# A change to a kernel

A Trainium2 kernel in Tile. Each change is traced through the code before it is run; then its result is given, and at the end why.

## The inputs

The reference program's inputs, by name, type and shape:

~~~text
L0_attn_u: float32 [8, 512, 256]
L0_attn_in_proj_w: float32 [1552, 256]
L0_attn_conv_w: float32 [1024, 1, 4]
L0_attn_conv_b: float32 [1024]
L0_attn_dt_bias: float32 [8]
L0_attn_A_log: float32 [8]
L0_attn_D: float32 [8]
L0_attn_fc_D_w: float32 [8, 512]
L0_attn_norm_w: float32 [512]
L0_attn_out_proj_w: float32 [256, 512]
L0_ffn_Wr: float32 [256, 8]
L0_ffn_br: float32 [8]
L0_ffn_W1: float32 [8, 256, 1024]
L0_ffn_b1: float32 [8, 1024]
L0_ffn_W2: float32 [8, 1024, 256]
L0_ffn_b2: float32 [8, 256]
L1_attn_Wq: float32 [256, 256]
L1_attn_Wk: float32 [256, 256]
L1_attn_Wv: float32 [256, 256]
L1_attn_Wo: float32 [256, 256]
L1_attn_W_down_kv: float32 [256, 64]
L1_attn_W_up_k: float32 [64, 256]
L1_attn_W_up_v: float32 [64, 256]
L1_ffn_router_w: float32 [8, 256]
L1_ffn_router_b: float32 [8]
L1_ffn_experts_inter: float32 [7, 256, 1024]
L1_ffn_experts_out: float32 [7, 1024, 256]
~~~

## The kernel

This version passes the check below. Parts that the changes do not touch are left out, as marked.

~~~python
from contextlib import ExitStack
import concourse.bass as bass
import concourse.tile as tile
from concourse import mybir
from concourse._compat import with_exitstack
from concourse.masks import make_identity
FP = mybir.dt.float32
I32 = mybir.dt.int32
AF = mybir.ActivationFunctionType
ALU = mybir.AluOpType
AX = mybir.AxisListType
PSUM = bass.MemoryType.PSUM
DRAM = bass.MemoryType.DRAM
P = 128
B, S, DM = 8, 512, 256
NT = B * S
NTILE = NT // P
TPB = S // P
KC = DM // P
EPS = 1e-5
DI, NH, HD, DS = 512, 8, 64, 128
HC = DI // P
NXBC = 8
NE, FF = 8, 1024
FC = FF // P
NBLK = (NT + NE * (P - 1)) // P
CAP = NT // NE
NE1 = NE - 1
NSLOT1 = NE1 * CAP
HALF = CAP // 2
AH, AD, DL = 16, 16, 64
VW = AH * (AD + 1) + 16
CLAMP = 10000.0
DECAY = 0.01 * 0.01
def bc(ap, axis, shape):
    return ap.unsqueeze(axis).to_broadcast(shape)
@with_exitstack
def tile_kernel(ctx: ExitStack, tc: tile.TileContext, t, out: bass.AP):
    nc = tc.nc
    V, A, G, T, Y = nc.vector, nc.scalar, nc.gpsimd, nc.tensor, nc.sync
    const = ctx.enter_context(tc.tile_pool(name="const", bufs=1))
    res = ctx.enter_context(tc.tile_pool(name="res", bufs=1))
    dram = ctx.enter_context(tc.tile_pool(name="dram", bufs=1, space=DRAM))
    def ctile(name, shape, dtype=FP, pool=None):
        return (pool or const).tile(shape, dtype, name=name, tag=name)
    def load(name, shape, pool=None):
        w = ctile("w_" + name, shape, pool=pool)
        Y.dma_start(out=w, in_=t[name])
        return w
    ident = ctile("ident", [P, P])
    make_identity(nc, ident)
    ones = ctile("ones", [P, P])
    G.memset(ones, 1.0)
    def triangle(name, op, cm, step):
        m = ctile(name, [P, P])
        G.affine_select(out=m, in_=ones, pattern=[[step, P]], compare_op=op, fill=0.0, base=0, channel_multiplier=cm)
        return m
# ... lines 58 to 62 left out
    G.iota(pidx, pattern=[[0, 1]], base=0, channel_multiplier=1, allow_small_or_imprecise_dtypes=True)
    iota_e = ctile("iota_e", [P, NE])
    G.iota(iota_e, pattern=[[1, NE]], base=-NE, channel_multiplier=0, allow_small_or_imprecise_dtypes=True)
    iota_t = ctile("iota_t", [P, NTILE])
    G.iota(iota_t, pattern=[[P, NTILE]], base=0, channel_multiplier=0, allow_small_or_imprecise_dtypes=True)
    iota_b = ctile("iota_b", [P, NBLK])
    G.iota(iota_b, pattern=[[1, NBLK]], base=0, channel_multiplier=0, allow_small_or_imprecise_dtypes=True)
    zero = ctile("zero", [P, DM])
    G.memset(zero, 0.0)
    x_sb = res.tile([P, NTILE, DM], FP, name="x_sb", tag="x_sb")
    xnT = res.tile([P, KC, NT], FP, name="xnT", tag="xnT")
    xd0 = dram.tile([NBLK * P, DM], FP, name="xd0", tag="xd0")
    yd0 = dram.tile([NBLK * P, DM], FP, name="yd0", tag="yd0")
    xd1 = dram.tile([NSLOT1, DM], FP, name="xd1", tag="xd1")
    yd1 = dram.tile([NSLOT1 + 1, DM], FP, name="yd1", tag="yd1")
    for b in range(B):
# ... lines 79 to 81 left out
        )
    def clear(dst, rows):
        n = rows // P
        A.dma_start(out=dst.rearrange("(p r) d -> p r d", p=P), in_=bc(zero, 1, [P, n, DM]))
    clear(xd0, NBLK * P)
    clear(xd1, NSLOT1)
    A.dma_start(out=yd1[NSLOT1 : NSLOT1 + 1, :], in_=zero[0:1, :])
    def norm_and_project(xn, w_proj, n_proj, proj, pool, psum):
        for b in range(B):
            mv = pool.tile([P, TPB, 2], FP, name="mv", tag="mv")
            for c in range(TPB):
                st = pool.tile([P, 6], FP, name="st", tag="st", bufs=4)
                V.bn_stats(st, x_sb[:, b * TPB + c, :])
                V.bn_aggr(mv[:, c, :], st)
            ve = pool.tile([P, TPB], FP, name="ve", tag="ve")
# ... lines 97 to 103 left out
            for k in range(KC):
                tp = psum.tile([P, S], FP, name="tp", tag="tp", bufs=3)
# ... lines 106 to 108 left out
            pp = psum.tile([P, TPB, n_proj], FP, name="pp", tag="pp", bufs=2)
# ... lines 110 to 116 left out
    def rsqrt(pool, v, shape):
        sq = pool.tile(shape, FP, name="rq_s", tag="rq_s")
        A.activation(sq, v, AF.Sqrt)
        r = pool.tile(shape, FP, name="rq_r", tag="rq_r")
        V.reciprocal(r, sq)
        h = pool.tile(shape, FP, name="rq_h", tag="rq_h")
        V.tensor_tensor(h, r, r, ALU.mult)
        V.tensor_tensor(h, h, v, ALU.mult)
        V.tensor_scalar(h, h, -0.5, 1.5, ALU.mult, ALU.add)
        V.tensor_tensor(r, r, h, ALU.mult)
        return r
    E3 = [P, NTILE, NE]
    def softmax_experts(pool, logits, bias):
        pr = pool.tile(E3, FP, name="pr", tag="pr")
        V.tensor_tensor(pr, logits, bc(bias, 1, E3), ALU.add)
        m = pool.tile([P, NTILE], FP, name="sm_m", tag="sm_m")
        V.tensor_reduce(m, pr, AX.X, ALU.max)
        V.tensor_tensor(pr, pr, bc(m, 2, E3), ALU.subtract)
        A.activation(pr, pr, AF.Exp)
        V.tensor_reduce(m, pr, AX.X, ALU.add)
        V.reciprocal(m, m)
        V.tensor_tensor(pr, pr, bc(m, 2, E3), ALU.mult)
        return pr
    def first_max(pool, pr, tag):
        m = pool.tile([P, NTILE], FP, name="fm_m" + tag, tag="fm_m" + tag)
        V.tensor_reduce(m, pr, AX.X, ALU.max)
        oh = pool.tile(E3, FP, name="fm_o" + tag, tag="fm_o" + tag)
        V.tensor_tensor(oh, pr, bc(m, 2, E3), ALU.is_equal)
        V.tensor_tensor(oh, oh, bc(iota_e, 1, E3), ALU.mult)
        i = pool.tile([P, NTILE], FP, name="fm_i" + tag, tag="fm_i" + tag)
        V.tensor_reduce(i, oh, AX.X, ALU.min)
        V.tensor_tensor(oh, bc(i, 2, E3), bc(iota_e, 1, E3), ALU.is_equal)
        return m, oh
    def ranks(pool, psum, mask):
        flat = mask.rearrange("p t e -> p (t e)")
        pre = psum.tile([P, NTILE * NE], FP, name="pre", tag="pp", bufs=2)
        T.matmul(pre, row_lt, flat, start=True, stop=True)
        tot = psum.tile([P, NTILE * NE], FP, name="tot", tag="pp", bufs=2)
        T.matmul(tot, ones, flat, start=True, stop=True)
        total = pool.tile(E3, FP, name="rk_t", tag="rk_t")
# ... lines 157 to 159 left out
        while sh < NTILE:
            nxt = pool.tile(E3, FP, name="rk_c", tag="rk_c", bufs=2)
# ... lines 162 to 165 left out
        rank = pool.tile(E3, FP, name="rk_r", tag="rk_r")
        V.tensor_tensor(rank, cum, total, ALU.subtract)
        V.tensor_tensor(rank, rank, pre.rearrange("p (t e) -> p t e", e=NE), ALU.add)
        n = pool.tile([P, NE], FP, name="rk_n", tag="rk_n")
        V.tensor_copy(n, cum[:, NTILE - 1, :])
        return rank, n
    def slots_of(pool, oh, where, tag):
        pick = pool.tile(E3, FP, name="so_p", tag="so_p")
        V.tensor_tensor(pick, oh, where, ALU.mult)
        s = pool.tile([P, NTILE], FP, name="so_s" + tag, tag="so_s" + tag)
        V.tensor_reduce(s, pick, AX.X, ALU.add)
        return s
    l0 = ctx.enter_context(ExitStack())
    l0c = l0.enter_context(tc.tile_pool(name="l0c", bufs=1))
# ... lines 180 to 194 left out
    sel = l0c.tile([NH, HC, P], FP, name="sel", tag="sel")
# ... lines 196 to 204 left out
    dt = l0c.tile(D3, FP, name="dt", tag="dt")
    da = l0c.tile(D3, FP, name="da", tag="da")
    gate = l0c.tile([P, NTILE], FP, name="gate", tag="gate")
    slot0 = l0c.tile([P, NTILE], I32, name="slot0", tag="slot0")
    w_idx = l0c.tile([P, NBLK], I32, name="w_idx", tag="w_idx")
    blk_oh = l0c.tile([NE, NBLK], FP, name="blk_oh", tag="blk_oh")
    xs = ctx.enter_context(ExitStack())
    xn = xs.enter_context(tc.tile_pool(name="x0", bufs=1, side="right")).tile(
        [P, NTILE, DM], FP, name="xn0", tag="xn0"
    )
    with tc.tile_pool(name="r0", bufs=2) as pool, tc.tile_pool(name="r0b", bufs=1) as big, tc.tile_pool(
        name="r0p", bufs=2, space=PSUM
    ) as psum:
        proj = big.tile([P, NTILE, 2 * NH + NE], FP, name="proj0", tag="proj0")
# ... lines 219 to 223 left out
        over = big.tile([P, NE, NTILE], FP, name="over", tag="over")
        V.tensor_tensor(over, bc(n, 2, [P, NE, NTILE]), bc(iota_t, 1, [P, NE, NTILE]), ALU.is_gt)
        nb = big.tile([P, NE], FP, name="nb", tag="nb")
        V.tensor_reduce(nb, over, AX.X, ALU.add)
        end = big.tile([P, NE], FP, name="end", tag="end")
# ... lines 229 to 231 left out
        first = big.tile([P, NE], FP, name="first", tag="first")
# ... lines 233 to 237 left out
        past = big.tile(B3, FP, name="past", tag="past")
        V.tensor_tensor(past, bc(end[:, : NE - 1], 1, B3), bc(iota_b, 2, B3), ALU.is_le)
        be = big.tile([P, NBLK], FP, name="be", tag="be")
# ... lines 241 to 249 left out
        v = big.tile(D3, FP, name="sp_v", tag="sp_v")
        V.tensor_tensor(v, proj[:, :, : 2 * NH], bc(dt_bias, 1, D3), ALU.add)
        u = big.tile(D3, FP, name="sp_u", tag="sp_u")
        A.activation(u, v, AF.Abs)
        A.activation(u, u, AF.Exp, scale=-1.0)
        z = big.tile(D3, FP, name="sp_z", tag="sp_z")
# ... lines 256 to 258 left out
        z2 = big.tile(D3, FP, name="sp_z2", tag="sp_z2")
# ... lines 260 to 269 left out
        ea = big.tile([P, 2 * NH], FP, name="ea", tag="ea")
# ... lines 271 to 273 left out
    with tc.tile_pool(name="m1", bufs=1) as p1, tc.tile_pool(name="m2", bufs=2) as p2, tc.tile_pool(
        name="mp", bufs=1, space=PSUM
    ) as psum, ExitStack() as es:
        def bank(name, shape):
            return psum.tile(shape, FP, name=name, tag="bank", bufs=4)
        def banks(name, shape):
            return psum.tile(shape, FP, name=name, tag="banks", bufs=2)
        def expert_block(j):
            xd = e2.tile([P, DM], FP, name="xd", tag="xd")
            Y.dma_start(out=xd, in_=xd0[j * P : (j + 1) * P, :])
            gat = dict(in_offset=bass.IndirectOffsetOnAxis(ap=w_idx[:, j : j + 1], axis=0), out_offset=None)
            w1 = e2.tile([P, KC * FF], FP, name="w1", tag="w1")
            G.indirect_dma_start(out=w1, in_=t["w1"], bounds_check=NE * P - 1, oob_is_err=False, **gat)
            w2 = e1.tile([P, FC * DM], FP, name="w2", tag="w2")
            G.indirect_dma_start(out=w2, in_=t["w2"], bounds_check=NE * P - 1, oob_is_err=False, **gat)
            b1 = e2.tile([P, FC], FP, name="b1", tag="b1")
            G.indirect_dma_start(out=b1, in_=t["b1"], bounds_check=NE * P - 1, oob_is_err=False, **gat)
            ohb = e2.tile([NE, P], FP, name="ohb", tag="ohb")
# ... lines 292 to 295 left out
            xdT = e2.tile([P, DM], FP, name="xdT", tag="xdT")
            A.copy(xdT, tp)
            hp = banks("h_ps", [P, FC, P])
            hT = e1.tile([P, FC, P], FP, name="hT", tag="hT")
# ... lines 300 to 314 left out
            yo = e2.tile([P, DM], FP, name="yo", tag="yo")
            A.copy(yo, yp)
            Y.dma_start(out=yd0[j * P : (j + 1) * P, :], in_=yo)
        def scan_chunk(c, d, b, xc, x_tok, b_tok, st, yT, step):
# ... lines 319 to 325 left out
            HP = [P, NH, HD]
            au = p1.tile(H3, FP, name="au", tag="au")
# ... lines 328 to 334 left out
            mt = p2.tile(H3, FP, name="mt", tag="mt")
# ... lines 336 to 338 left out
            cbm = p2.tile([P, P], FP, name="cbm", tag="cbm")
            V.tensor_tensor(cbm, cb, msk, ALU.mult)
            V.tensor_tensor(mt, mt, bc(cbm, 1, H3), ALU.mult)
            xdt = p2.tile([P, DI], FP, name="xdt", tag="xdt")
# ... lines 343 to 357 left out
            if not first:
                ar = p1.tile([P, NH, HD], FP, name="ar", tag="ar")
# ... lines 360 to 366 left out
                ex = p2.tile([P, HC, P], FP, name="ex", tag="ex")
# ... lines 368 to 373 left out
            if not last:
# ... lines 375 to 377 left out
                dec = p2.tile([P, 2, NH], FP, name="dec", tag="dec")
                A.activation(dec, dp, AF.Exp)
                xdd = p1.tile([P, DI], FP, name="xdd", tag="xdd")
# ... lines 381 to 392 left out
        def state_space(b):
            toks = slice(b * S, (b + 1) * S)
            zs = p1.tile([P, HC, S], FP, name="zs", tag="zs")
            xc = p1.tile([P, NXBC, S], FP, name="xc", tag="xc")
            for o in range(HC + NXBC):
# ... lines 398 to 406 left out
                cv = p2.tile([P, S], FP, name="cv", tag="cv")
# ... lines 408 to 413 left out
            x_tok = p1.tile([P, TPB, DI], FP, name="x_tok", tag="x_tok")
            b_tok = p1.tile([P, TPB, 2, P], FP, name="b_tok", tag="b_tok")
# ... lines 416 to 425 left out
            yT = p1.tile([P, HC, S], FP, name="yT", tag="yT")
# ... lines 427 to 429 left out
            fd = p1.tile([NH, S], FP, name="fd", tag="fd")
# ... lines 431 to 439 left out
            st = [p1.tile([P, DI], FP, name=f"st{d}", tag=f"st{d}") for d in range(2)]
# ... lines 441 to 452 left out
            ms = p2.tile([P, TPB], FP, name="ms", tag="ms")
# ... lines 454 to 461 left out
        done = 0
        for b in range(B):
            state_space(b)
            if b == 0:
                xs.close()
                e1 = es.enter_context(tc.tile_pool(name="e1", bufs=1, side="right"))
                e2 = es.enter_context(tc.tile_pool(name="e2", bufs=2, side="right"))
# ... lines 469 to 474 left out
            for i in range(NTILE - TPB if b == B - 1 else 0, NTILE if b == B - 1 else NTILE - TPB):
                yg = e2.tile([P, DM], FP, name="yg", tag="xd")
# ... lines 477 to 484 left out
    l1c = ctx.enter_context(tc.tile_pool(name="l1c", bufs=1))
    w_r = load("w_r", [P, KC, NE], l1c)
    rb = load("rb", [P, NE], l1c)
# ... lines 488 to 493 left out
    Y.dma_start(out=hv[:DL, :, :AD], in_=t["w_uv"])
    G.memset(hv[DL : DL + 1, :, AD : AD + 1], 1.0)
    NBAND = 2 * S - P
    band = l1c.tile([P, NBAND], FP, name="band", tag="band")
    G.iota(band, pattern=[[1, NBAND]], base=P - S, channel_multiplier=-1, allow_small_or_imprecise_dtypes=True)
    A.activation(band, band, AF.Abs)
    A.activation(band, band, AF.Exp, scale=-DECAY)
    slot1 = [l1c.tile([P, NTILE], I32, name=f"slot1{k}", tag=f"slot1{k}") for k in range(2)]
    wsel = [l1c.tile([P, NTILE], FP, name=f"wsel{k}", tag=f"wsel{k}") for k in range(2)]
    xn = xs.enter_context(tc.tile_pool(name="x1", bufs=1, side="right")).tile(
        [P, NTILE, DM], FP, name="xn1", tag="xn1"
    )
    with tc.tile_pool(name="r1", bufs=2) as pool, tc.tile_pool(name="r1b", bufs=1) as big, tc.tile_pool(
        name="r1p", bufs=2, space=PSUM
    ) as psum:
        proj = big.tile([P, NTILE, NE], FP, name="proj1", tag="proj1")
# ... lines 510 to 512 left out
        rest = big.tile(E3, FP, name="rest", tag="rest")
# ... lines 514 to 516 left out
        mask = big.tile(E3, FP, name="mask", tag="mask")
        for m, oh in ((m1, oh1), (m2, oh2)):
            pos = big.tile([P, NTILE], FP, name="pos", tag="pos")
# ... lines 520 to 522 left out
        rank, _ = ranks(big, psum, mask)
        noop = big.tile([P, NTILE], FP, name="noop", tag="noop")
        V.tensor_tensor(noop, pr[:, :, NE1], mask[:, :, NE1], ALU.mult)
        valid = big.tile(E3, FP, name="valid", tag="valid")
        V.tensor_scalar(valid, rank, float(CAP), None, ALU.is_lt)
        G.memset(valid[:, :, NE1 : NE1 + 1], 0.0)
        base = big.tile([P, NE], FP, name="base", tag="base")
        V.tensor_scalar(base, iota_e, float(CAP), float(NE * CAP - NSLOT1), ALU.mult, ALU.add)
        V.tensor_tensor(rank, rank, bc(base, 1, E3), ALU.add)
        for k, (m, oh) in enumerate(((m1, oh1), (m2, oh2))):
            V.tensor_tensor(oh, oh, valid, ALU.mult)
            sl = slots_of(big, oh, rank, "k")
            V.tensor_scalar(sl, sl, float(NSLOT1), None, ALU.add)
            V.tensor_copy(slot1[k], sl)
            V.tensor_copy(wsel[k], slots_of(big, oh, pr, "w"))
        for i in range(NTILE):
            xi = x_sb[:, i, :]
            V.scalar_tensor_tensor(xi, xn[:, i, :], noop[:, i : i + 1], xi, ALU.mult, ALU.add)
            for k in range(2):
                G.indirect_dma_start(
                    out=xd1, out_offset=bass.IndirectOffsetOnAxis(ap=slot1[k][:, i : i + 1], axis=0),
                    in_=xn[:, i, :], in_offset=None, bounds_check=NSLOT1 - 1, oob_is_err=False,
                )
    with tc.tile_pool(name="a1", bufs=1) as p1, tc.tile_pool(name="a2", bufs=2) as p2, tc.tile_pool(
        name="ap", bufs=1, space=PSUM
    ) as psum, ExitStack() as es:
        def bank(name, shape):
            return psum.tile(shape, FP, name=name, tag="bank", bufs=1)
        w_kv = p1.tile([P, KC, DL], FP, name="w_kv", tag="w_kv")
        w_kt = p2.tile([P, KC, DM], FP, name="w_kt", tag="qT", bufs=6)
        Y.dma_start(out=w_kt, in_=t["w_kt"])
        w_vt = p2.tile([P, KC, DM], FP, name="w_vt", tag="kT", bufs=6)
        Y.dma_start(out=w_vt, in_=t["w_vt"])
        w_dn = p1.tile([P, KC, DL], FP, name="w_dn", tag="w_dn")
        Y.dma_start(out=w_dn, in_=t["w_dn"])
        V.tensor_tensor(w_kt, w_kt, w_vt, ALU.add)
        for k in range(KC):
            wp = bank("wp", [P, DL])
            for o in range(KC):
                T.matmul(wp, w_kt[:, o, k * P : (k + 1) * P], w_dn[:, o, :], start=(o == 0), stop=(o == KC - 1))
            V.tensor_copy(w_kv[:, k, :], wp)
        def expert(e):
            w1 = e1.tile([P, KC, FF], FP, name="e_w1", tag="e_w1")
            Y.dma_start(out=w1, in_=t["ei"][e])
            w2 = e1.tile([P, FC, DM], FP, name="e_w2", tag="e_w2")
            Y.dma_start(out=w2, in_=t["eo"][e])
            for half in range(2):
                at = slice(e * CAP + half * HALF, e * CAP + (half + 1) * HALF)
                xd = e2.tile([P, 2, DM], FP, name="e_xd", tag="e_rows")
                Y.dma_start(out=xd, in_=xd1[at, :].rearrange("(c p) d -> p c d", p=P))
                xdT = e1.tile([P, KC, HALF], FP, name="e_xdT", tag="e_xdT")
                tp = bank("e_tp", [P, KC, HALF])
                for k in range(KC):
                    for c in range(2):
                        T.transpose(tp[:, k, c * P : (c + 1) * P], xd[:, c, k * P : (k + 1) * P], ident)
                A.copy(xdT, tp)
                yield
                hT = e1.tile([P, FC, HALF], FP, name="e_hT", tag="e_hT")
                for f in range(FC):
                    hp = bank("e_hp", [P, HALF])
                    for k in range(KC):
                        T.matmul(hp, w1[:, k, f * P : (f + 1) * P], xdT[:, k, :], start=(k == 0), stop=(k == KC - 1))
                    A.activation(hT[:, f, :], hp, AF.Relu)
                    yield
                yo = e2.tile([P, 2, DM], FP, name="e_yo", tag="e_rows")
                for c in range(2):
                    yp = bank("e_yp", [P, DM])
                    for f in range(FC):
                        T.matmul(yp, hT[:, f, c * P : (c + 1) * P], w2[:, f, :], start=(f == 0), stop=(f == FC - 1))
                        if f % 2 == 1 and f < FC - 1:
                            yield
                    A.copy(yo[:, c, :], yp)
                    yield
                Y.dma_start(out=yd1[at, :].rearrange("(c p) d -> p c d", p=P), in_=yo)
        def project(b, got):
            toks = slice(b * S, (b + 1) * S)
            lp = bank("lp", [DL, S])
            for k in range(KC):
                T.matmul(lp, w_kv[:, k, :], xnT[:, k, toks], start=(k == 0), stop=(k == KC - 1))
            lat = p1.tile([DL + 1, S], FP, name="lat", tag="lat")
            G.memset(lat[DL : DL + 1, :], 1.0)
            A.copy(lat[:DL, :], lp)
            yield
            for n in ("q", "k"):
                flat = p1.tile([P, KC, S], FP, name=n + "c", tag="qkc")
                for o in range(KC):
                    ps = bank(n + "p", [P, S])
                    if n == "q":
                        for k in range(KC):
                            T.matmul(
                                ps, w_q[:, k, o * P : (o + 1) * P], xnT[:, k, toks],
                                start=(k == 0), stop=(k == KC - 1),
                            )
                        A.mul(flat[:, o, :], ps, 1.0 / 16.0)
                    else:
                        T.matmul(ps, w_uk[:, o * P : (o + 1) * P], lat[:DL, :], start=True, stop=True)
                        A.copy(flat[:, o, :], ps)
                    yield
                rows = dram.tile([DM, S], FP, name=n + "d", tag=n + "d", bufs=2)
                Y.dma_start(out=rows.rearrange("(o p) s -> p o s", p=P), in_=flat)
                for g in range(4):
                    wide = p2.tile([P, S], FP, name=n + "T", tag=n + "T", bufs=6)
                    for i in range(4):
                        h = 4 * g + i
                        Y.dma_start(out=wide[32 * i : 32 * i + AD, :], in_=rows[h * AD : (h + 1) * AD, :])
                    got.append(wide)
            vt = p2.tile([P, TPB, VW], FP, name="vt", tag="vt")
            for c in range(TPB):
                vp = bank("vp", [P, VW])
                T.matmul(vp, lat[:, c * P : (c + 1) * P], w_uv, start=True, stop=True)
                A.copy(vt[:, c, :], vp)
                yield
            got.append(vt)
        def finish(b, oT):
            for c in range(TPB):
                fp = bank("fin", [P, DM])
                for j in range(KC):
                    T.matmul(fp, oT[:, j, c * P : (c + 1) * P], w_o[:, j, :], start=(j == 0), stop=(j == KC - 1))
                xi = x_sb[:, b * TPB + c, :]
                V.tensor_tensor(xi, xi, fp, ALU.add)
                yield
            finished.add(b)
            if b in combined:
                send(b)
        def send(b):
            for i in range(b * TPB, (b + 1) * TPB):
                Y.dma_start(out=out[i * P : (i + 1) * P, :], in_=x_sb[:, i, :])
        def combine(b):
            for i in range(b * TPB, (b + 1) * TPB):
                xi = x_sb[:, i, :]
                for k in range(2):
                    yg = e2.tile([P, DM], FP, name="yg1", tag="yg1")
                    G.indirect_dma_start(
                        out=yg, out_offset=None, in_=yd1,
                        in_offset=bass.IndirectOffsetOnAxis(ap=slot1[k][:, i : i + 1], axis=0),
                        bounds_check=NSLOT1, oob_is_err=False,
                    )
                    V.scalar_tensor_tensor(xi, yg, wsel[k][:, i : i + 1], xi, ALU.mult, ALU.add)
                yield
            combined.add(b)
            if b in finished:
                send(b)
        class Step:
            def __init__(self, b, g, c, inputs):
                self.b, self.g, self.c = b, g, c
                self.q, self.k, self.v = inputs[g], inputs[4 + g], inputs[8]
            def scores(self):
                cols = slice(self.c * P, (self.c + 1) * P)
                self.sp = [psum.tile([P, S], FP, name="s_ps", tag="s_ps", bufs=4) for _ in range(4)]
                for i in range(4):
                    r = slice(32 * i, 32 * i + AD)
                    T.matmul(self.sp[i], self.q[r, cols], self.k[r, :], start=True, stop=True)
            def softmax(self):
                at = S - P - self.c * P
                self.p = []
                for i in range(4):
                    s1 = p2.tile([P, S], FP, name="s1", tag="s1", bufs=8)
                    V.tensor_scalar(s1, self.sp[i], -CLAMP, CLAMP, ALU.max, ALU.min)
                    mx = p2.tile([P, 1], FP, name="mx", tag="mx", bufs=4)
                    V.tensor_tensor_reduce(
                        out=s1, in0=s1, in1=band[:, at : at + S], scale=1.0,
                        scalar=-3.0e38, op0=ALU.mult, op1=ALU.max, accum_out=mx,
                    )
                    ng = p2.tile([P, 1], FP, name="ng", tag="ng", bufs=4)
                    G.tensor_scalar(ng, mx, -1.0, None, ALU.mult)
                    A.activation(s1, s1, AF.Exp, bias=ng)
                    self.p.append(s1)
            def transpose(self, pT, heads):
                cc = self.c % 2
                for i in heads:
                    pp = psum.tile([P, TPB, P], FP, name="p_ps", tag="p_ps", bufs=2)
                    for k in range(TPB):
                        T.transpose(pp[:, k, :], self.p[i][:, k * P : (k + 1) * P], ident)
                    A.copy(pT[i][:, :, cc * P : (cc + 1) * P], pp)
            def values(self, pT, op, ks):
                half = self.c // 2
                for k in ks:
                    for i in range(4):
                        h = 4 * self.g + i
                        T.matmul(
                            op[32 * i : 32 * i + 32, half * 2 * P : (half + 1) * 2 * P],
                            self.v[:, k, h * (AD + 1) : h * (AD + 1) + 32], pT[i][:, k, :],
                            start=(k == 0), stop=(k == TPB - 1),
                        )
        def divide(g, op, od, rd, oT):
            os = p1.tile([P, S], FP, name="os", tag="os")
            V.tensor_copy(os, op)
            Y.dma_start(out=od[g].rearrange("i r s -> (i r) s"), in_=os)
            if g % 2 == 0:
                return
            j = g // 2
            sm = p2.tile([P, 32], FP, name="sm", tag="sm")
            for gg in range(2):
                Y.dma_start(out=oT[64 * gg : 64 * gg + 64, j, :], in_=od[2 * j + gg, :, :AD, :])
                Y.dma_start(
                    out=sm[64 * gg : 64 * gg + 64, :],
                    in_=od[2 * j + gg, :, AD, :].rearrange("i (p f) -> i p f", f=32),
                )
            V.reciprocal(sm, sm)
            Y.dma_start(out=rd[8 * j : 8 * j + 8, :].rearrange("h (p f) -> (h p) f", f=32), in_=sm)
            rb = p1.tile([P, S], FP, name="rb", tag="rb")
            Y.dma_start(out=rb, in_=bc(rd[8 * j : 8 * j + 8, :], 1, [8, AD, S]))
            G.tensor_tensor(oT[:, j, :], oT[:, j, :], rb, ALU.mult)
        got = []
        for _ in project(0, got):
            pass
        xs.close()
        e1 = es.enter_context(tc.tile_pool(name="f1", bufs=1, side="right"))
        e2 = es.enter_context(tc.tile_pool(name="f2", bufs=2, side="right"))
        with tc.manual_schedule(engines={mybir.EngineType.PE}):
            finished, combined = set(), set()
            urgent, idle, rows = [], [expert(e) for e in range(NE1)], [combine(b) for b in range(B)]
            def fill(n=1):
                for _ in range(n):
                    while queue := urgent or idle:
                        try:
                            next(queue[0])
                            break
                        except StopIteration:
                            queue.pop(0)
            def gather():
                try:
                    next(rows[0])
                except StopIteration:
                    rows.pop(0)
            steps = [(b, g, c) for b in range(B) for g in range(4) for c in range(TPB)]
            step = Step(*steps[0], got)
            step.scores()
            step.softmax()
            behind = None
            coming = []
            for n, (b, g, c) in enumerate(steps):
                if g == 0 and c == 0:
                    od = dram.tile([4, 4, 32, S], FP, name="od", tag="od", bufs=2)
                    rd = dram.tile([AH, S], FP, name="rd", tag="rd", bufs=2)
                    oT = p1.tile([P, KC, S], FP, name="oT", tag="oT")
                if g == 1 and c == 0 and b + 1 < B:
                    coming = []
                    urgent.append(project(b + 1, coming))
                if c == 0:
                    op = psum.tile([P, S], FP, name="o_ps", tag="o_ps", bufs=1)
                if c % 2 == 0:
                    pT = [p2.tile([P, TPB, 2 * P], FP, name="pT", tag="pT", bufs=7) for _ in range(4)]
                last = n + 1 == len(steps)
                if not last:
                    if steps[n + 1][1:] == (0, 0):
                        while urgent:
                            fill()
                        got = coming
                    ahead = Step(*steps[n + 1], got)
                    ahead.scores()
                    ahead.softmax()
                begun = n >= 6
                if begun:
                    fill(2)
                if behind:
                    behind(range(2) if c % 2 == 0 else range(2, 4))
                    if c % 2 == 1:
                        behind = None
                if begun:
                    fill()
                step.transpose(pT, (0, 1))
                if begun:
                    fill()
                step.transpose(pT, (2, 3))
                if c % 2 == 1:
                    def behind(ks, step=step, pT=pT, op=op, oT=oT, od=od, rd=rd):
                        step.values(pT, op, ks)
                        if ks[-1] == TPB - 1 and step.c == TPB - 1:
                            divide(step.g, op, od, rd, oT)
                            if step.g == 3:
                                urgent.append(finish(step.b, oT))
                    if last:
                        behind(range(4))
                if not last:
                    step = ahead
                if not idle and rows:
                    gather()
            while urgent or idle:
                fill()
            while rows:
                gather()
def layout(i):
    import numpy as np
    def rows(w):
        return w.reshape(-1, P, w.shape[-1]).transpose(1, 0, 2)
    def cols(v):
        return v.reshape(-1, P).T
    def every(v):
        return np.tile(v[None, :], (P, 1))
    w_in = i["L0_attn_in_proj_w"].T
    n_in = w_in.shape[1] - 2 * NH
    a = {
        "u": i["L0_attn_u"].reshape(NT, DM),
        "w_in": rows(w_in[:, :n_in]),
        "w_small": rows(np.concatenate([w_in[:, n_in:], i["L0_ffn_Wr"]], axis=1)),
        "w_out": rows(i["L0_attn_out_proj_w"].T),
        "norm_w": cols(i["L0_attn_norm_w"]),
        "conv_w": rows(i["L0_attn_conv_w"].reshape(-1, 4)),
        "conv_b": cols(i["L0_attn_conv_b"]),
        "d_rep": cols(np.repeat(i["L0_attn_D"], HD)),
        "d_col": i["L0_attn_D"].reshape(NH, 1),
        "fcd": rows(i["L0_attn_fc_D_w"].T),
        "dt_bias": every(np.tile(i["L0_attn_dt_bias"], 2)),
        "a_log": every(np.tile(i["L0_attn_A_log"], 2)),
        "br": every(i["L0_ffn_br"]),
        "b2": i["L0_ffn_b2"],
        "w1": i["L0_ffn_W1"].reshape(NE, KC, P, FF).transpose(0, 2, 1, 3).reshape(NE * P, KC * FF),
        "w2": i["L0_ffn_W2"].reshape(NE, FC, P, DM).transpose(0, 2, 1, 3).reshape(NE * P, FC * DM),
        "b1": i["L0_ffn_b1"].reshape(NE, FC, P).transpose(0, 2, 1).reshape(NE * P, FC),
        "w_r": rows(i["L1_ffn_router_w"].T),
        "rb": every(i["L1_ffn_router_b"]),
        "w_q": rows(i["L1_attn_Wq"]),
        "w_kt": rows(i["L1_attn_Wk"].T),
        "w_vt": rows(i["L1_attn_Wv"].T),
        "w_o": rows(i["L1_attn_Wo"]),
        "w_dn": rows(i["L1_attn_W_down_kv"]),
        "w_uk": i["L1_attn_W_up_k"],
        "w_uv": i["L1_attn_W_up_v"].reshape(DL, AH, AD),
        "ei": i["L1_ffn_experts_inter"].reshape(NE1, KC, P, FF).transpose(0, 2, 1, 3),
        "eo": i["L1_ffn_experts_out"].reshape(NE1, FC, P, DM).transpose(0, 2, 1, 3),
    }
    return {k: np.ascontiguousarray(v) for k, v in a.items()}
def build(arrays):
    import concourse.bacc as bacc
    nc = bacc.Bacc("TRN2", target_bir_lowering=False, num_devices=1)
    t = {
        k: nc.dram_tensor(f"in_{k}_dram", v.shape, mybir.dt.from_np(v.dtype), kind="ExternalInput").ap()
        for k, v in arrays.items()
    }
    out = nc.dram_tensor("out_0_dram", (NT, DM), FP, kind="ExternalOutput").ap()
    with tile.TileContext(nc) as tc:
        tile_kernel(tc, t, out)
    return nc
def kernel(**inputs):
    import numpy as np
    from concourse.bass_utils import run_bass_kernel_spmd
    arrays = layout({k: np.asarray(v) for k, v in inputs.items()})
    nc = build(arrays)
    r = run_bass_kernel_spmd(nc, [{f"in_{k}_dram": v for k, v in arrays.items()}], core_ids=[0])
    return r.results[0]["out_0_dram"].reshape(B, S, DM)
~~~

## The check

Each version is built for the chip and then run in the instruction-level simulator with its race detector on. The run must end, and the outputs must be finite and agree with the reference within bounds. A version can fail by a data race, a semaphore race, a deadlock, NaN or inf, wrong values, a read of memory that it has not written, or a refusal by the build. The simulator fills memory that was never written with NaN and refuses most reads of bytes that still belong to an earlier tile. Tile gives a tile its slot at its first write; tiles of one tag take their slots in the order in which the code first writes them, while other ready work may be reordered; a deadlock over slots is found when the kernel is built.

## Change 1, to the kernel above

~~~diff
--- before.py
+++ after.py
@@ -561,39 +561,54 @@
             for o in range(KC):
                 T.matmul(wp, w_kt[:, o, k * P : (k + 1) * P], w_dn[:, o, :], start=(o == 0), stop=(o == KC - 1))
             V.tensor_copy(w_kv[:, k, :], wp)
-        def expert(e):
+        def expert_rows(e, half):
+            at = slice(e * CAP + half * HALF, e * CAP + (half + 1) * HALF)
+            xd = e2.tile([P, 2, DM], FP, name="e_xd", tag="e_rows")
+            Y.dma_start(out=xd, in_=xd1[at, :].rearrange("(c p) d -> p c d", p=P))
+            return xd
+        def expert_w1(e):
             w1 = e1.tile([P, KC, FF], FP, name="e_w1", tag="e_w1")
             Y.dma_start(out=w1, in_=t["ei"][e])
-            w2 = e1.tile([P, FC, DM], FP, name="e_w2", tag="e_w2")
-            Y.dma_start(out=w2, in_=t["eo"][e])
-            for half in range(2):
-                at = slice(e * CAP + half * HALF, e * CAP + (half + 1) * HALF)
-                xd = e2.tile([P, 2, DM], FP, name="e_xd", tag="e_rows")
-                Y.dma_start(out=xd, in_=xd1[at, :].rearrange("(c p) d -> p c d", p=P))
-                xdT = e1.tile([P, KC, HALF], FP, name="e_xdT", tag="e_xdT")
-                tp = bank("e_tp", [P, KC, HALF])
-                for k in range(KC):
+            return w1
+        def experts():
+            w1, xd = expert_w1(0), expert_rows(0, 0)
+            for e in range(NE1):
+                w2 = e1.tile([P, FC, DM], FP, name="e_w2", tag="e_w2")
+                Y.dma_start(out=w2, in_=t["eo"][e])
+                for half in range(2):
+                    at = slice(e * CAP + half * HALF, e * CAP + (half + 1) * HALF)
+                    xdT = e1.tile([P, KC, HALF], FP, name="e_xdT", tag="e_xdT")
+                    tp = bank("e_tp", [P, KC, HALF])
+                    for k in range(KC):
+                        for c in range(2):
+                            T.transpose(tp[:, k, c * P : (c + 1) * P], xd[:, c, k * P : (k + 1) * P], ident)
+                    A.copy(xdT, tp)
+                    yield
+                    hT = e1.tile([P, FC, HALF], FP, name="e_hT", tag="e_hT")
+                    for f in range(FC):
+                        hp = bank("e_hp", [P, HALF])
+                        for k in range(KC):
+                            T.matmul(
+                                hp, w1[:, k, f * P : (f + 1) * P], xdT[:, k, :], start=(k == 0), stop=(k == KC - 1)
+                            )
+                        A.activation(hT[:, f, :], hp, AF.Relu)
+                        yield
+                    if half == 0:
+                        xd = expert_rows(e, 1)
+                    elif e + 1 < NE1:
+                        w1, xd = expert_w1(e + 1), expert_rows(e + 1, 0)
+                    yo = e2.tile([P, 2, DM], FP, name="e_yo", tag="e_rows")
                     for c in range(2):
-                        T.transpose(tp[:, k, c * P : (c + 1) * P], xd[:, c, k * P : (k + 1) * P], ident)
-                A.copy(xdT, tp)
-                yield
-                hT = e1.tile([P, FC, HALF], FP, name="e_hT", tag="e_hT")
-                for f in range(FC):
-                    hp = bank("e_hp", [P, HALF])
-                    for k in range(KC):
-                        T.matmul(hp, w1[:, k, f * P : (f + 1) * P], xdT[:, k, :], start=(k == 0), stop=(k == KC - 1))
-                    A.activation(hT[:, f, :], hp, AF.Relu)
-                    yield
-                yo = e2.tile([P, 2, DM], FP, name="e_yo", tag="e_rows")
-                for c in range(2):
-                    yp = bank("e_yp", [P, DM])
-                    for f in range(FC):
-                        T.matmul(yp, hT[:, f, c * P : (c + 1) * P], w2[:, f, :], start=(f == 0), stop=(f == FC - 1))
-                        if f % 2 == 1 and f < FC - 1:
-                            yield
-                    A.copy(yo[:, c, :], yp)
-                    yield
-                Y.dma_start(out=yd1[at, :].rearrange("(c p) d -> p c d", p=P), in_=yo)
+                        yp = bank("e_yp", [P, DM])
+                        for f in range(FC):
+                            T.matmul(
+                                yp, hT[:, f, c * P : (c + 1) * P], w2[:, f, :], start=(f == 0), stop=(f == FC - 1)
+                            )
+                            if f % 2 == 1 and f < FC - 1:
+                                yield
+                        A.copy(yo[:, c, :], yp)
+                        yield
+                    Y.dma_start(out=yd1[at, :].rearrange("(c p) d -> p c d", p=P), in_=yo)
         def project(b, got):
             toks = slice(b * S, (b + 1) * S)
             lp = bank("lp", [DL, S])
@@ -638,8 +653,10 @@
                 fp = bank("fin", [P, DM])
                 for j in range(KC):
                     T.matmul(fp, oT[:, j, c * P : (c + 1) * P], w_o[:, j, :], start=(j == 0), stop=(j == KC - 1))
+                fo = e2.tile([P, DM], FP, name="fo", tag="row1", bufs=4)
+                A.copy(fo, fp)
                 xi = x_sb[:, b * TPB + c, :]
-                V.tensor_tensor(xi, xi, fp, ALU.add)
+                G.tensor_tensor(xi, xi, fo, ALU.add)
                 yield
             finished.add(b)
             if b in combined:
@@ -647,46 +664,56 @@
         def send(b):
             for i in range(b * TPB, (b + 1) * TPB):
                 Y.dma_start(out=out[i * P : (i + 1) * P, :], in_=x_sb[:, i, :])
-        def combine(b):
-            for i in range(b * TPB, (b + 1) * TPB):
-                xi = x_sb[:, i, :]
+        def combine():
+            held = []
+            for i in range(NTILE):
+                held.append((i, [e2.tile([P, DM], FP, name="yg1", tag="row1", bufs=4) for _ in range(2)]))
                 for k in range(2):
-                    yg = e2.tile([P, DM], FP, name="yg1", tag="yg1")
                     G.indirect_dma_start(
-                        out=yg, out_offset=None, in_=yd1,
+                        out=held[-1][1][k], out_offset=None, in_=yd1,
                         in_offset=bass.IndirectOffsetOnAxis(ap=slot1[k][:, i : i + 1], axis=0),
                         bounds_check=NSLOT1, oob_is_err=False,
                     )
-                    V.scalar_tensor_tensor(xi, yg, wsel[k][:, i : i + 1], xi, ALU.mult, ALU.add)
                 yield
-            combined.add(b)
-            if b in finished:
-                send(b)
+                if i:
+                    add(*held.pop(0))
+            add(*held.pop(0))
+        def add(i, yg):
+            xi = x_sb[:, i, :]
+            for k in range(2):
+                V.scalar_tensor_tensor(xi, yg[k], wsel[k][:, i : i + 1], xi, ALU.mult, ALU.add)
+            b = i // TPB
+            if i % TPB == TPB - 1:
+                combined.add(b)
+                if b in finished:
+                    send(b)
         class Step:
             def __init__(self, b, g, c, inputs):
                 self.b, self.g, self.c = b, g, c
                 self.q, self.k, self.v = inputs[g], inputs[4 + g], inputs[8]
             def scores(self):
                 cols = slice(self.c * P, (self.c + 1) * P)
-                self.sp = [psum.tile([P, S], FP, name="s_ps", tag="s_ps", bufs=4) for _ in range(4)]
+                at = S - P - self.c * P
+                sp = [psum.tile([P, S], FP, name="s_ps", tag="s_ps", bufs=4) for _ in range(4)]
                 for i in range(4):
                     r = slice(32 * i, 32 * i + AD)
-                    T.matmul(self.sp[i], self.q[r, cols], self.k[r, :], start=True, stop=True)
-            def softmax(self):
-                at = S - P - self.c * P
-                self.p = []
+                    T.matmul(sp[i], self.q[r, cols], self.k[r, :], start=True, stop=True)
+                self.p = [p2.tile([P, S], FP, name="s1", tag="s1", bufs=12) for _ in range(4)]
+                self.ng = []
                 for i in range(4):
-                    s1 = p2.tile([P, S], FP, name="s1", tag="s1", bufs=8)
-                    V.tensor_scalar(s1, self.sp[i], -CLAMP, CLAMP, ALU.max, ALU.min)
-                    mx = p2.tile([P, 1], FP, name="mx", tag="mx", bufs=4)
+                    V.tensor_scalar(self.p[i], sp[i], -CLAMP, CLAMP, ALU.max, ALU.min)
+                for i in range(4):
+                    mx = p2.tile([P, 1], FP, name="mx", tag="mx", bufs=12)
                     V.tensor_tensor_reduce(
-                        out=s1, in0=s1, in1=band[:, at : at + S], scale=1.0,
+                        out=self.p[i], in0=self.p[i], in1=band[:, at : at + S], scale=1.0,
                         scalar=-3.0e38, op0=ALU.mult, op1=ALU.max, accum_out=mx,
                     )
-                    ng = p2.tile([P, 1], FP, name="ng", tag="ng", bufs=4)
+                    ng = p2.tile([P, 1], FP, name="ng", tag="ng", bufs=12)
                     G.tensor_scalar(ng, mx, -1.0, None, ALU.mult)
-                    A.activation(s1, s1, AF.Exp, bias=ng)
-                    self.p.append(s1)
+                    self.ng.append(ng)
+            def exps(self, heads):
+                for i in heads:
+                    A.activation(self.p[i], self.p[i], AF.Exp, bias=self.ng[i])
             def transpose(self, pT, heads):
                 cc = self.c % 2
                 for i in heads:
@@ -694,9 +721,9 @@
                     for k in range(TPB):
                         T.transpose(pp[:, k, :], self.p[i][:, k * P : (k + 1) * P], ident)
                     A.copy(pT[i][:, :, cc * P : (cc + 1) * P], pp)
-            def values(self, pT, op, ks):
+            def values(self, pT, op):
                 half = self.c // 2
-                for k in ks:
+                for k in range(TPB):
                     for i in range(4):
                         h = 4 * self.g + i
                         T.matmul(
@@ -704,13 +731,17 @@
                             self.v[:, k, h * (AD + 1) : h * (AD + 1) + 32], pT[i][:, k, :],
                             start=(k == 0), stop=(k == TPB - 1),
                         )
-        def divide(g, op, od, rd, oT):
-            os = p1.tile([P, S], FP, name="os", tag="os")
-            V.tensor_copy(os, op)
+        def divide(b, g, op, od, rd, held):
+            os = p1.tile([P, S], FP, name="os", tag="row", bufs=2)
+            A.copy(os, op)
             Y.dma_start(out=od[g].rearrange("i r s -> (i r) s"), in_=os)
+            yield
             if g % 2 == 0:
                 return
             j = g // 2
+            if j == 0:
+                held.append(p1.tile([P, KC, S], FP, name="oT", tag="oT"))
+            oT = held[0]
             sm = p2.tile([P, 32], FP, name="sm", tag="sm")
             for gg in range(2):
                 Y.dma_start(out=oT[64 * gg : 64 * gg + 64, j, :], in_=od[2 * j + gg, :, :AD, :])
@@ -718,90 +749,95 @@
                     out=sm[64 * gg : 64 * gg + 64, :],
                     in_=od[2 * j + gg, :, AD, :].rearrange("i (p f) -> i p f", f=32),
                 )
+            yield
             V.reciprocal(sm, sm)
             Y.dma_start(out=rd[8 * j : 8 * j + 8, :].rearrange("h (p f) -> (h p) f", f=32), in_=sm)
-            rb = p1.tile([P, S], FP, name="rb", tag="rb")
+            rb = p1.tile([P, S], FP, name="rb", tag="row", bufs=2)
             Y.dma_start(out=rb, in_=bc(rd[8 * j : 8 * j + 8, :], 1, [8, AD, S]))
+            yield
+            yield
             G.tensor_tensor(oT[:, j, :], oT[:, j, :], rb, ALU.mult)
+            yield
+            if g == 3:
+                urgent.insert(0, finish(b, oT))
         got = []
         for _ in project(0, got):
             pass
         xs.close()
         e1 = es.enter_context(tc.tile_pool(name="f1", bufs=1, side="right"))
         e2 = es.enter_context(tc.tile_pool(name="f2", bufs=2, side="right"))
-        with tc.manual_schedule(engines={mybir.EngineType.PE}):
+        ENG = mybir.EngineType
+        with tc.manual_schedule(engines={ENG.PE, ENG.DVE, ENG.Activation, ENG.Pool, ENG.SP}):
             finished, combined = set(), set()
-            urgent, idle, rows = [], [expert(e) for e in range(NE1)], [combine(b) for b in range(B)]
-            def fill(n=1):
-                for _ in range(n):
-                    while queue := urgent or idle:
-                        try:
-                            next(queue[0])
-                            break
-                        except StopIteration:
-                            queue.pop(0)
-            def gather():
-                try:
-                    next(rows[0])
-                except StopIteration:
-                    rows.pop(0)
+            urgent, idle, chains = [], [experts()], []
+            rows = combine()
+            def fill():
+                while queue := urgent or idle:
+                    try:
+                        next(queue[0])
+                        return True
+                    except StopIteration:
+                        queue.pop(0)
+                return False
             steps = [(b, g, c) for b in range(B) for g in range(4) for c in range(TPB)]
-            step = Step(*steps[0], got)
-            step.scores()
-            step.softmax()
-            behind = None
-            coming = []
-            for n, (b, g, c) in enumerate(steps):
-                if g == 0 and c == 0:
-                    od = dram.tile([4, 4, 32, S], FP, name="od", tag="od", bufs=2)
-                    rd = dram.tile([AH, S], FP, name="rd", tag="rd", bufs=2)
-                    oT = p1.tile([P, KC, S], FP, name="oT", tag="oT")
-                if g == 1 and c == 0 and b + 1 < B:
-                    coming = []
-                    urgent.append(project(b + 1, coming))
-                if c == 0:
-                    op = psum.tile([P, S], FP, name="o_ps", tag="o_ps", bufs=1)
-                if c % 2 == 0:
-                    pT = [p2.tile([P, TPB, 2 * P], FP, name="pT", tag="pT", bufs=7) for _ in range(4)]
-                last = n + 1 == len(steps)
-                if not last:
-                    if steps[n + 1][1:] == (0, 0):
-                        while urgent:
-                            fill()
-                        got = coming
-                    ahead = Step(*steps[n + 1], got)
-                    ahead.scores()
-                    ahead.softmax()
+            N = len(steps)
+            done = []
+            pT, op, pair = {}, {}, None
+            inputs = {0: got}
+            for n in range(N + 3):
+                if n < N:
+                    b, g, c = steps[n]
+                    if (g, c) == (2, 0) and b + 1 < B:
+                        inputs[b + 1] = []
+                        urgent.append(project(b + 1, inputs[b + 1]))
+                    if (g, c) == (0, 0):
+                        od = dram.tile([4, 4, 32, S], FP, name="od", tag="od", bufs=2)
+                        rd = dram.tile([AH, S], FP, name="rd", tag="rd", bufs=2)
+                        scratch = (od, rd, [])
+                    now = Step(b, g, c, inputs[b])
+                    now.scratch = scratch
+                    done.append(now)
+                    now.scores()
+                for chain in list(chains):
+                    if next(chain, "end") == "end":
+                        chains.remove(chain)
                 begun = n >= 6
                 if begun:
-                    fill(2)
-                if behind:
-                    behind(range(2) if c % 2 == 0 else range(2, 4))
-                    if c % 2 == 1:
-                        behind = None
+                    fill()
+                if 1 <= n <= N:
+                    done[n - 1].exps((0, 1))
+                m = n - 2
+                if m >= 0 and m % 2 == 0 and m >= 2:
+                    s = done[m - 1]
+                    if s.c == 1:
+                        s_op = psum.tile([P, S], FP, name="o_ps", tag="o_ps", bufs=1)
+                    s.values(s_pT, s_op)
+                    if s.c == TPB - 1:
+                        chains.append(divide(s.b, s.g, s_op, *s.scratch))
+                        next(chains[-1])
+                if 0 <= m < N:
+                    if m % 2 == 0:
+                        s_pT = [p2.tile([P, TPB, 2 * P], FP, name="pT", tag="pT", bufs=5) for _ in range(4)]
+                    done[m].transpose(s_pT, (0, 1))
                 if begun:
                     fill()
-                step.transpose(pT, (0, 1))
+                if 1 <= n <= N:
+                    done[n - 1].exps((2,))
+                if 0 <= m < N:
+                    done[m].transpose(s_pT, (2, 3))
+                if 1 <= n <= N:
+                    done[n - 1].exps((3,))
                 if begun:
-                    fill()
-                step.transpose(pT, (2, 3))
-                if c % 2 == 1:
-                    def behind(ks, step=step, pT=pT, op=op, oT=oT, od=od, rd=rd):
-                        step.values(pT, op, ks)
-                        if ks[-1] == TPB - 1 and step.c == TPB - 1:
-                            divide(step.g, op, od, rd, oT)
-                            if step.g == 3:
-                                urgent.append(finish(step.b, oT))
-                    if last:
-                        behind(range(4))
-                if not last:
-                    step = ahead
-                if not idle and rows:
-                    gather()
-            while urgent or idle:
-                fill()
-            while rows:
-                gather()
+                    if not fill():
+                        next(rows, None)
+                    if n % 2 and not fill():
+                        next(rows, None)
+            while fill() or chains:
+                for chain in list(chains):
+                    if next(chain, "end") == "end":
+                        chains.remove(chain)
+            for _ in rows:
+                pass
 def layout(i):
     import numpy as np
     def rows(w):
~~~

### Trace

1. The hunks, in order.
- `expert` becomes one generator `experts()`; the next `xd` (tag `e_rows`, 2 slots) and next `w1` (tag `e_w1`, 1 slot) load before `yo`.
- `finish`: new SBUF tile `fo`, tag `row1`, `bufs=4`; ScalarE copies `fp` (tag `bank`, 1 slot) into it, GpSimd adds it to `x_sb`.
- `combine()`: one generator over 32 tiles, two `yg1` tiles per trip on tag `row1`; `add` runs one trip late.
- `scores` takes over clamp and max; `s1`, `mx`, `ng` go to 12 slots; `exps` is split off.
- `values` runs all four `k`.
- `divide` becomes a generator; `os` and `rb` share tag `row`, `bufs=2`; `oT` is made at `j == 0`; `finish` goes to the front of `urgent`.
- `manual_schedule` now lists PE, DVE, Activation, Pool and SP. The loop runs `n` to `N + 3` = 131; `pT` has 5 slots; `project` starts at `(2, 0)`.

2. Experts. The first writes on `e_rows` are xd(0,0), xd(0,1), yo(0,0), xd(1,0), yo(0,1). Can a write wait on a later release? xd(1,0) needs xd(0,1) or yo(0,0) free; the transposes of the one and the store of the other are both traced earlier. `expert_w1(e + 1)` follows the last `w1` matmul of half 1. `at` is unchanged. Two slots and one slot are enough.

3. Operands. `G.tensor_tensor(xi, xi, fo, ALU.add)` reads SBUF only, as the Trainium skill's "PSUM — Partial Sum Buffer" requires of GpSimd. `A.copy(fo, fp)` and `A.copy(os, op)` are fp32 PSUM reads on ScalarE. PSUM holds `bank` 1, `s_ps` 4, `p_ps` 2, `o_ps` 1: 8 banks, as before.

4. Space. `s1` grows by 4 × 2048 bytes, `pT` shrinks by 2 × 4096, `row` equals `os` plus `rb`, and `row1` has 4 × 1024 against 2 × 1024. The net growth is about 2 KiB plus the small `mx` and `ng` slots. The total cannot be formed from the printed lines.

5. Attention pipeline. Trip `n` traces `scores(n)`, `exps(n - 1)` and `transpose(n - 2)`. Each transpose reads `p` one trip after its Exp. At `scores(n)` steps n, n−1 and n−2 are live, 12 `s1` tiles, and step n−3 was transposed in trip n−1. The count fits exactly.

6. `pT` and `o_ps`. At n = 2, `s_pT` is made for steps 0 and 1. At n = 4, `s.values(s_pT, s_op)` for step 1 comes before `s_pT` is rebound, so the old four tiles have their last reads traced before the new writes. At n = 6 step 3 fills the second half of `s_op`, and `next(chains[-1])` traces `A.copy(os, op)` at once. At n = 130, m = 128 handles step 127. Five slots and one bank suffice.

7. `project` and `divide`. At n = 8 only groups 2 and 3 of `qT` and `kT` still have scores to come: 2 + 4 = 6 slots. `project` has 1 + 2 + 2 + 4 = 9 yields and ends by n = 11, so `inputs[1][8]` exists at n = 16. For g = 3 of batch b the chain starts at n = 16b + 18, loads `oT` at +19, writes `rb` at +20, multiplies at +22 and inserts `finish(b)` at n = 16b + 23. The next `oT` is first written at 16b + 27, after `finish(b)`. On tag `row`, the multiply that frees `rb` is traced in the chain loop ahead of that trip's `os`. These close.

8. How many `row1` tiles does `combine` hold at its `yield`? Trip 0 holds 2. On resume `if i:` skips `add`, and trip 1 gathers two more: 4. On each later resume `add(*held.pop(0))` frees two and the next trip writes two. From i = 1 on, every `yield` leaves all four slots taken, and their readers in `add` are not yet traced.

9. Does a `finish` fall inside that stretch? `experts()` yields 1 + 8 + 2 × 4 = 17 per half, 238 in all. Up to n = 95 `urgent` takes six `project` runs (54) and `finish` 0 to 4 (20), 312 in total. Fills run 3 per even trip and 4 per odd trip from n = 6: 308 through n = 93, 311 through n = 94. At n = 95 the first fill is number 312. The second traces the last store to `yd1` and returns False. The last two call `next(rows, None)`, for tiles 0 and 1. Trips 96 to 102 add 1, 2, 1, 2, 1, 2, 1, reaching i = 11. `finish(5)` is inserted at n = 103 with the gathers of tiles 10 and 11 in all four slots. The earlier `finish` runs, b = 0 to 4, had the tag to themselves.

10. Following n = 103. The first fill traces the `fin` matmuls of c = 0, then `A.copy(fo, fp)`, the first write of a fifth `row1` tile. It needs a slot that only `add(10)` on VectorE can free. `next(rows, None)` runs only when `fill()` is False, and all four fills of this odd trip go to `finish`. At n = 104 `now.scores()` is traced first, `project(7)` takes the fills of 104 to 106, and `add(10)` comes only after that. The cycle:
- `add(10)` stands on DVE behind `V.tensor_scalar(self.p[i], sp[i], ...)` of step 104.
- That clamp needs the score matmuls of step 104, which stand on PE behind the `fin` matmuls of c = 1.
- Those need the single `bank` slot, freed only by `A.copy(fo, fp)` of c = 0.
- That copy needs `add(10)`.

The Trainium skill's "PSUM — Partial Sum Buffer" states that the VectorE queue is strict FIFO and that matmuls start and complete in program order. The Trainium skill does not say what `manual_schedule` does; the code uses it to fix the traced order, and DVE is newly in its set, so `add(10)` cannot move forward.

11. Is the finding sensitive to a miscount in step 9? `rows` needs 32 calls at no more than 1.5 per trip, which is over 21 trips, and a `finish` arrives every 16 trips (103, 119). One of them lands in the stretch even if the start shifts by several trips.

12. Remaining places. The gathers read `yd1` after the last expert store is traced, and row `NSLOT1` is written by the zero DMA. `send(b)` still needs both `finished` and `combined`. The removed `while urgent: fill()` is covered by the count in step 7. `x_sb` updates from GpSimd and VectorE touch tracked tiles.

13. Weighing. The slot cycle on `row1` at n = 103 follows from printed lines on every schedule that keeps DVE and PE in traced order, and it should be found at build time. A refusal for SBUF space is possible but rests on about 2 KiB of growth against an unknown total. The forecast is a deadlock.

Verdict before the run: it deadlocks (chance of passing: 7 in 100).

### Result

The version deadlocked.

~~~text
DeadlockException: Deadlock detected!
Tile fin_10592 (needed by I-10593, InstMatmult from kernel.py::655) is waiting for a slot of tag 'bank' of pool 'ap' (bufs=1); all of that tag's slots are held by e_yp_10502.
If the tiles on a line above must be live at the same time, raise bufs= for their tag or give some of them another tag.
  line 897, in kernel: nc = build(arrays)
  line 890, in build: with tile.TileContext(nc) as tc:
~~~

## Trying a fix

`fin_10592` waits for the single `bank` slot, held by `e_yp_10502`. Before n = 23 there are 59 fills; `project(1)` takes 9, `experts()` 50. As 50 = 2 × 17 + 16, it is suspended at f = 5 of c = 1, with `yp` unfinished. `urgent.insert(0, finish(b, oT))` then puts the `fin` matmul ahead of the remaining `e_yp` matmuls on PE. The mid-sum `yield` is older; the new timing lands on it. The repair is to finish an open sum before urgent work, `project` included. A flag in `fill` does so without a ninth bank and keeps the yields. The trace's steps 8 to 10 describe a separate slot fault: `fo` against four held `yg1` tiles. Moving `fo` to tag `row` cures that without space.

~~~diff
--- before.py
+++ after.py
@@ -606,5 +606,5 @@
                             )
                             if f % 2 == 1 and f < FC - 1:
-                                yield
+                                yield True
                         A.copy(yo[:, c, :], yp)
                         yield
@@ -654,5 +654,5 @@
                 for j in range(KC):
                     T.matmul(fp, oT[:, j, c * P : (c + 1) * P], w_o[:, j, :], start=(j == 0), stop=(j == KC - 1))
-                fo = e2.tile([P, DM], FP, name="fo", tag="row1", bufs=4)
+                fo = p1.tile([P, DM], FP, name="fo", tag="row", bufs=2)
                 A.copy(fo, fp)
                 xi = x_sb[:, b * TPB + c, :]
@@ -772,8 +772,9 @@
             urgent, idle, chains = [], [experts()], []
             rows = combine()
+            summing = [None]
             def fill():
-                while queue := urgent or idle:
+                while queue := (idle if summing[0] else urgent or idle):
                     try:
-                        next(queue[0])
+                        summing[0] = next(queue[0])
                         return True
                     except StopIteration:
~~~

An open `yp` now delays urgent work by at most three fills. `project` still ends before its batch starts, and `finish` ends before the next `oT` write. On `row`, at most one `rb` waits for a reader still to be traced, and each `fo` is read at once, so two slots suffice. The four `row1` slots serve `combine` alone. No allocation grows. The SBUF total and effects of left-out lines remain the risk; a pass is likely. Chance of passing: 85 in 100.

The patched version passed the check.

The pass bears out the count: once no `yp` is left unfinished when `urgent` is served, the reported wait is gone. It does not prove the `row1` fault, since moving `fo` to tag `row` was not tested alone, and nothing ran on a chip. The patch cures the fault for the check. It gives up up to three fills of `urgent`'s precedence and lets `fo` share two slots with `os` and `rb`. One flag covers `project` and `finish` alike.

## Why change 1 failed

`bank` has one slot and PE keeps the traced order. The first matmul on a new `bank` tile waits for the slot and holds back every later PE instruction. The matmuls that the older tile still needs must therefore be traced before it; here the last `e_yp` matmuls were traced behind the `fin` matmul, so `A.copy(yo[:, c, :], yp)` could never free the slot.

Before the change arithmetic alone protected the same yields: 64 fills per batch less 13 urgent ones leave 51 = 3 × 17. While the experts lasted, `finish` entered at yield 3 of a half and later `project` runs at yield 9.

On a chip. The build stops while the instructions are being ordered, so no program exists and nothing reaches a chip.

The trace in hindsight. The outcome was foreseen by a cause that the build did not report. Step 10 decided it with a `row1` cycle at n = 103; the reported cycle on `bank` comes 80 trips earlier, so step 13 rests its forecast on a cycle that the build never reached. Step 2 checked `e_rows` and `e_w1` but not `bank`. Step 9's counts (238, 308, 312) hold but were never taken modulo 17. The `row1` cycle was never run alone: the patched version moves `fo` off that tag together with the other edits. The pass shows that the patched version fits, which settles step 4's doubt for it.

To carry over. When a change alters how many generator steps run per trip under a fixed engine order, list each `yield` at which live tiles hold every slot of a tag. Then count whether another generator that writes a new tile of that tag can be resumed there, ahead of an instruction that the release needs.
